# A change to a kernel

A Trainium2 kernel in Tile for eight cores. Each change is traced through the code before it is run; then its result is given, and at the end why.

## The inputs

From the reference program:

~~~python
kernel_name = 'mk_xattn_ffn_d1_seqx_r4_092552'
~~~

The reference program's inputs, by name, type and shape, before any split over the cores:

~~~text
x: bfloat16 [4, 512, 512]
ctx_1024: bfloat16 [4, 512, 256]
L0_xattn_Wq: bfloat16 [128, 256]
L0_xattn_bq: bfloat16 [128]
L0_xattn_Wk: bfloat16 [128, 256]
L0_xattn_bk: bfloat16 [128]
L0_ffn_ln1_w: bfloat16 [512]
L0_ffn_ln2_w: bfloat16 [512]
L0_ffn_wq: bfloat16 [512, 2048]
L0_ffn_wk: bfloat16 [512, 2048]
L0_ffn_wv: bfloat16 [512, 2048]
L0_ffn_wo: bfloat16 [2048, 512]
L0_ffn_gate_w: bfloat16 [16, 512]
L0_ffn_eg_w: bfloat16 [16, 352, 512]
L0_ffn_eu_w: bfloat16 [16, 352, 512]
L0_ffn_ed_w: bfloat16 [16, 512, 352]
L0_ffn_sg_w: bfloat16 [704, 512]
L0_ffn_su_w: bfloat16 [704, 512]
L0_ffn_sd_w: bfloat16 [512, 704]
~~~

## The kernel

This version passes the check below.

~~~python
import contextlib
import numpy as np
from concourse import bass, mybir
from concourse.libnrt import (
    PhysicalAddress,
    get_dma_mask_from_physical,
    logical_to_physical_core_id,
)
F32 = mybir.dt.float32
F16 = mybir.dt.float16
BF16 = mybir.dt.bfloat16
I32 = mybir.dt.int32
AF = mybir.ActivationFunctionType
ALU = mybir.AluOpType
AX = mybir.AxisListType
P = 128
NH = 8
NE = 8
I = 352
I_START = (0, 128, 224)
BATCH = ("core_a", "core_b")
def input_shard_spec():
    return {
        "x": (BATCH, None, None),
        "ctx_1024": (BATCH, None, None),
        "L0_ffn_wq": (None, "hbm"),
        "L0_ffn_wk": (None, "hbm"),
        "L0_ffn_wv": (None, "hbm"),
        "L0_ffn_wo": ("hbm", None),
        "L0_ffn_eg_w": ("hbm", None, None),
        "L0_ffn_eu_w": ("hbm", None, None),
        "L0_ffn_ed_w": ("hbm", None, None),
        "L0_ffn_sg_w": ("hbm", None),
        "L0_ffn_su_w": ("hbm", None),
        "L0_ffn_sd_w": (None, "hbm"),
    }
def phys(logical, node):
    return logical_to_physical_core_id(logical, node, trn_type="TRN2")
def route(arm, rank):
    dst = phys(arm.logical - arm.logical % 8 + rank, arm.node_id_4)
    pa = PhysicalAddress.from_phys(dst)
    return dict(pid=pa.pnc, routing_id=pa.rid, dma_engine_mask=get_dma_mask_from_physical(arm.pa.phys, dst))
def kernel(tc, ins, outs):
    nc = tc.nc
    V, S, G, T, SP = nc.vector, nc.scalar, nc.gpsimd, nc.tensor, nc.sync
    W = {k.replace("L0_ffn_", "").replace("L0_xattn_", "xa_"): v for k, v in ins.items()}
    out = outs[0]
    with (
        tc.tile_pool(name="const", bufs=1) as cp,
        tc.tile_pool(name="weights", bufs=1) as wp,
        tc.tile_pool(name="acts", bufs=1) as ap,
        tc.tile_pool(name="work", bufs=2) as kp,
        tc.psum_pool(name="mm", bufs=6) as mm,
        tc.psum_pool(name="acc", bufs=1) as accp,
    ):
        def bank(shape, dt=F32):
            return mm.tile(shape, dt, name="bank", tag="bank")
        stack = contextlib.ExitStack()
        E = mybir.EngineType
        stack.enter_context(tc.manual_schedule(engines={E.PE, E.Pool, E.DVE, E.Activation, E.SP}))
        xaw = cp.tile([P, 2, 256], BF16, name="xaw", tag="ln2")
        S.dma_start(out=xaw[:, 0], in_=W["xa_Wq"][:, :])
        S.dma_start(out=xaw[:, 1], in_=W["xa_Wk"][:, :])
        ctxT = ap.tile([P, 2, 512], BF16, name="ctxT")
        SP.dma_start_transpose(out=ctxT[:], in_=W["ctx_1024"][0])
        x_sb = ap.tile([P, 4, 512], BF16, name="x_sb")
        for c in range(2):
            SP.dma_start(out=x_sb[:, 2 * c:2 * c + 2],
                         in_=W["x"][0, c * 256:(c + 1) * 256].rearrange("(t p) d -> p t d", p=P))
        xab = cp.tile([P, 2], BF16, name="xab")
        with nc.allow_non_contiguous_dma(reason="bias columns"):
            G.dma_start(out=xab[:, 0:1], in_=W["xa_bq"][:].rearrange("(p o) -> p o", o=1))
            G.dma_start(out=xab[:, 1:2], in_=W["xa_bk"][:].rearrange("(p o) -> p o", o=1))
        xT = ap.tile([P, 4, 512], BF16, name="xT", tag="xnT")
        SP.dma_start_transpose(out=xT[:], in_=W["x"][0])
        ln1 = cp.tile([P, 512], BF16, name="ln1")
        SP.dma_start(out=ln1[:], in_=W["ln1_w"][:].partition_broadcast(P))
        wqkv = []
        for j, nm in enumerate(("wq", "wk", "wv")):
            t = wp.tile([P, 4, 1024], BF16, name=nm)
            SP.dma_start(out=t[:], in_=W[nm].rearrange("(k p) n -> p k n", p=P))
            wqkv.append(t)
        gateT = wp.tile([P, 4, 16], BF16, name="gateT")
        SP.dma_start_transpose(out=gateT[:], in_=W["gate_w"][:, :])
        ln2 = cp.tile([P, 512], BF16, name="ln2", tag="ln2")
        wo = wp.tile([P, 8, 512], BF16, name="wo")
        gT, uT, dT = [], [], []
        for j in range(3):
            n = 1 if j == 0 else 4
            g = wp.tile([P, 4, n * I], BF16, name=f"gT{j}")
            u = wp.tile([P, 4, n * I], BF16, name=f"uT{j}")
            d = wp.tile([P, 3, n * 512], BF16, name=f"dT{j}")
            if j == 0:
                src = (W["sg_w"][:, :], W["su_w"][:, :], W["sd_w"][:, :])
            else:
                es = slice(4 * j - 4, 4 * j)
                src = tuple(W[k][es].rearrange("e a b -> (e a) b") for k in ("eg_w", "eu_w", "ed_w"))
            if j == 2:
                SP.dma_start(out=ln2[:], in_=W["ln2_w"][:].partition_broadcast(P))
                SP.dma_start(out=wo[:], in_=W["wo"].rearrange("(k p) n -> p k n", p=P))
            SP.dma_start_transpose(out=d[:, 2:3], in_=src[2][:, 224:352])
            SP.dma_start_transpose(out=d[:, 0:2], in_=src[2][:, 0:256])
            SP.dma_start_transpose(out=g[:], in_=src[0])
            SP.dma_start_transpose(out=u[:], in_=src[1])
            gT.append(g), uT.append(u), dT.append(d)
        def clear_overlap(j):
            G.memset(dT[j][0:32, 2, :], 0.0)
        def expert(e):
            if e is None:
                return gT[0], uT[0], dT[0], 0, 0
            j, o = e // 4 + 1, e % 4
            return gT[j], uT[j], dT[j], o * I, o * 512
        dummy = kp.tile([P, 512], BF16, name="dummy", tag="prob1", bufs=3)
        V.memset(dummy[:], 0.0)
        def keep_warm(n):
            ps = bank([P, 512])
            for _ in range(n):
                T.matmul(ps[:], lhsT=dummy[:, :P], rhs=dummy[:], start=True, stop=True)
        keep_warm(7)
        id16 = cp.tile([P, P], F16, name="id16")
        idb = cp.tile([P, P], BF16, name="idb")
        mask = cp.tile([P, P], BF16, name="mask")
        for t in (idb, id16):
            G.memset(t[:], 0.0)
            G.affine_select(out=t[:], in_=t[:], compare_op=ALU.not_equal, fill=1.0, base=0,
                            pattern=[[-1, P]], channel_multiplier=1)
        half_id = cp.tile([P, P], F16, name="half_id")
        G.tensor_scalar(out=half_id[:], in0=id16[:], scalar1=0.5, scalar2=None, op0=ALU.mult)
        mhalf = cp.tile([P, 8], F32, name="mhalf")
        G.memset(mhalf[:, 0:4], -0.5)
        G.memset(mhalf[:, 4:8], 0.5)
        xawT = kp.tile([P, 2, 2, P], BF16, name="xawT", tag="prob0", bufs=3)
        ps = bank([P, 2, 2, P], BF16)
        for j in range(2):
            for c in range(2):
                T.transpose(ps[:, j, c], xaw[:, j, c * P:(c + 1) * P], idb[:])
        V.tensor_copy(xawT[:, 0], ps[:, 0])
        S.copy(xawT[:, 1], ps[:, 1])
        xabf = cp.tile([P, 2], F32, name="xabf")
        V.tensor_copy(xabf[:], xab[:])
        stat = ap.tile([P, 4, 2], F32, name="stat")
        def x_stats(t):
            bs = kp.tile([P, 6], F32, name="bs")
            V.bn_stats(out=bs[:], in_=x_sb[:, t])
            V.bn_aggr(out=stat[:, t], in_=bs[:])
        qk = ap.tile([P, 2, 512], F16, name="qk")
        for j in range(2):
            ps = bank([P, 512])
            for c in range(2):
                T.matmul(ps[:], lhsT=xawT[:, j, c], rhs=ctxT[:, c], start=c == 0, stop=c == 1)
            if j:
                V.tensor_scalar(out=qk[:, j], in0=ps[:], scalar1=xabf[:, j:j + 1], scalar2=None, op0=ALU.add)
            else:
                S.activation(out=qk[:, j], in_=ps[:], func=AF.Identity, bias=xabf[:, j:j + 1], scale=1.0)
        keep_warm(4)
        att = ap.tile([P, 4, 512], F16, name="att")
        sts, eps = [], []
        for m in range(4):
            ps = bank([P, 512])
            T.matmul(ps[:], lhsT=qk[:, 0, m * P:(m + 1) * P], rhs=qk[:, 1], start=True, stop=True)
            st = kp.tile([P, 3], F32, name="xa_st", bufs=4)
            sts.append(st), eps.append(ps)
        keep_warm(8)
        x_stats(0)
        for m in range(4):
            V.tensor_reduce(out=sts[m][:, 0:1], in_=eps[m][:], axis=AX.X, op=ALU.max, negate=True)
            S.activation(out=att[:, m], in_=eps[m][:], func=AF.Exp, bias=sts[m][:, 0:1], scale=1.0,
                         accum_out=sts[m][:, 1:2])
            if m == 1:
                x_stats(1)
        base = ap.tile([P, 4], F32, name="base")
        sig = ap.tile([P, 4], F32, name="sig")
        rstd = ap.tile([P, 4], F32, name="rstd")
        diag = kp.tile([P, 4, P], F16, name="diag", tag="prob1", bufs=3)
        def x_std(c):
            cs = slice(2 * c, 2 * c + 2)
            V.tensor_scalar(out=base[:, cs], in0=stat[:, cs, 1], scalar1=1e-5, scalar2=None, op0=ALU.add)
            G.tensor_tensor(out=sig[:, cs], in0=base[:, cs], in1=mhalf[:, 4:6], op=ALU.pow)
        def x_diag(c):
            for t in range(2 * c, 2 * c + 2):
                V.tensor_scalar(out=diag[:, t], in0=id16[:], scalar1=sig[:, t:t + 1], scalar2=None, op0=ALU.mult)
        x_std(0)
        attT = ap.tile([P, 4, 512], F16, name="attT")
        tps = [bank([P, 2, 512], F16) for _ in range(2)]
        for m in range(4):
            V.reciprocal(sts[m][:, 2:3], sts[m][:, 1:2])
            V.tensor_scalar(out=att[:, m], in0=att[:, m], scalar1=sts[m][:, 2:3], scalar2=None, op0=ALU.mult)
            for k in range(4):
                T.transpose(tps[k // 2][:, k % 2, m * P:(m + 1) * P], att[:, m, k * P:(k + 1) * P], id16[:])
            if m == 1:
                x_stats(2)
        x_diag(0)
        for k in range(4):
            (S.copy if k % 2 else V.tensor_copy)(attT[:, k], tps[k // 2][:, k % 2])
        x_stats(3)
        x_std(1)
        G.tensor_tensor(out=rstd[:], in0=base[:], in1=mhalf[:, 0:4], op=ALU.pow)
        x1ps = []
        for t in range(4):
            ps = bank([P, 512]) if t < 2 else accp.tile([P, 512], F32, name=f"acc{t % 2}")
            for k in range(4):
                T.matmul(ps[:], lhsT=xT[:, k, t * P:(t + 1) * P], rhs=attT[:, k], start=k == 0, stop=False)
            if t == 2:
                x_diag(1)
            T.matmul(ps[:], lhsT=diag[:, t], rhs=x_sb[:, t], start=False, stop=True)
            x1ps.append(ps)
        eps11 = ap.tile([P, 4], F32, name="eps11")
        eps5 = ap.tile([P, 4], F32, name="eps5")
        shift = ap.tile([P, 4], F32, name="shift")
        V.tensor_scalar(out=eps11[:], in0=base[:], scalar1=1e-11, scalar2=None, op0=ALU.mult)
        V.tensor_scalar(out=eps5[:], in0=base[:], scalar1=1e-5, scalar2=None, op0=ALU.mult)
        V.scalar_tensor_tensor(out=shift[:], in0=stat[:, :, 0], scalar=-1.0, in1=rstd[:], op0=ALU.mult, op1=ALU.mult)
        G.memset(mask[:], 0.0)
        G.affine_select(out=mask[:], in_=mask[:], compare_op=ALU.is_ge, fill=-1e9, base=0,
                        pattern=[[-1, P]], channel_multiplier=1)
        ones = cp.tile([P, P], F16, name="ones")
        tri = cp.tile([P, P], F16, name="tri")
        G.memset(ones[:], 1.0)
        G.affine_select(out=tri[:], in_=ones[:], compare_op=ALU.is_ge, fill=0.0, base=0,
                        pattern=[[1, P]], channel_multiplier=-1)
        iota_i = kp.tile([P, P], I32, name="iota_i", tag="qT", bufs=3)
        iota = cp.tile([P, P], F16, name="iota")
        G.iota(iota_i[:], pattern=[[1, P]], base=1, channel_multiplier=0)
        G.tensor_copy(iota[:], iota_i[:])
        x1 = ap.tile([P, 4, 512], F16, name="x1")
        y = ap.tile([P, 4, 512], F16, name="y")
        hT = ap.tile([P, 4, 512], F16, name="hT", tag="att")
        stat2 = ap.tile([P, 4, 2], F32, name="stat2")
        f1 = ap.tile([P, 4], F32, name="f1")
        t2 = ap.tile([P, 4], F32, name="t2")
        h1s = {}
        def norm1_stat(t):
            bs = kp.tile([P, 6], F32, name="bs")
            V.bn_stats(out=bs[:], in_=x1ps[t][:])
            V.bn_aggr(out=stat2[:, t], in_=bs[:])
        def norm1_f(c):
            cs = slice(2 * c, 2 * c + 2)
            V.scalar_tensor_tensor(out=t2[:, cs], in0=stat2[:, cs, 1], scalar=1.0 + 1e-6, in1=eps11[:, cs],
                                   op0=ALU.mult, op1=ALU.add)
            G.tensor_tensor(out=f1[:, cs], in0=t2[:, cs], in1=mhalf[:, 0:2], op=ALU.pow)
        def norm1_h(c):
            h = h1s[c] = kp.tile([P, 2, 512], F16, name="h", tag="h2", bufs=2)
            nb = kp.tile([P, 1], F32, name="nb")
            t = 2 * c + 1
            V.scalar_tensor_tensor(out=nb[:], in0=stat2[:, t, 0:1], scalar=-1.0, in1=f1[:, t:t + 1],
                                   op0=ALU.mult, op1=ALU.mult)
            S.activation(out=y[:, t], in_=x1ps[t][:], func=AF.Identity, bias=nb[:], scale=f1[:, t:t + 1])
            V.tensor_scalar(out=y[:, t - 1], in0=x1ps[t - 1][:], scalar1=stat2[:, t - 1, 0:1],
                            scalar2=f1[:, t - 1:t], op0=ALU.subtract, op1=ALU.mult)
            for i in range(2):
                V.tensor_tensor(out=h[:, i], in0=y[:, 2 * c + i], in1=ln1[:], op=ALU.mult)
        def norm1_trans(c):
            ps = bank([P, 4, 256], F16)
            for i in range(2):
                for k in range(4):
                    T.transpose(ps[:, k, i * P:(i + 1) * P], h1s[c][:, i, k * P:(k + 1) * P], id16[:])
            cols = slice(c * 256, (c + 1) * 256)
            V.tensor_copy(hT[:, 0:2, cols], ps[:, 0:2])
            S.copy(hT[:, 2:4, cols], ps[:, 2:4])
        def norm1_res(c):
            cs = slice(2 * c, 2 * c + 2)
            for t in range(2 * c, 2 * c + 2):
                if t % 2:
                    S.activation(out=x1[:, t], in_=x1ps[t][:], func=AF.Identity, bias=shift[:, t:t + 1],
                                 scale=rstd[:, t:t + 1])
                else:
                    V.tensor_scalar(out=x1[:, t], in0=x1ps[t][:], scalar1=rstd[:, t:t + 1],
                                    scalar2=shift[:, t:t + 1], op0=ALU.mult, op1=ALU.add)
            rs = kp.tile([P, 2], F32, name="rs")
            G.tensor_tensor(out=rs[:], in0=stat2[:, cs, 1], in1=eps5[:, cs], op=ALU.add)
            G.tensor_tensor(out=rs[:], in0=rs[:], in1=mhalf[:, 0:2], op=ALU.pow)
            G.tensor_tensor(out=rs[:], in0=rs[:], in1=t2[:, cs], op=ALU.mult)
            G.tensor_tensor(out=rs[:], in0=rs[:], in1=f1[:, cs], op=ALU.mult)
            for i, t in enumerate(range(2 * c, 2 * c + 2)):
                G.tensor_scalar(out=y[:, t], in0=y[:, t], scalar1=rs[:, i:i + 1], scalar2=None, op0=ALU.mult)
        norm1_stat(0)
        norm1_stat(1)
        norm1_f(0)
        norm1_stat(2)
        norm1_h(0)
        norm1_trans(0)
        norm1_stat(3)
        norm1_f(1)
        kT = ap.tile([P, NH, 512], F16, name="kT")
        v = ap.tile([P, 4, 1024], F16, name="v")
        sendb = ap.tile([P, 4, 512], F16, name="sendb", tag="xnT")
        iscale = float(1.0 / np.sqrt(np.float32(128)))
        qTs, probs, aos, aoTs = {}, {}, {}, {}
        def v_proj(t, n):
            ps = bank([P, 512])
            for k in range(4):
                T.matmul(ps[:], lhsT=hT[:, k, t * P:(t + 1) * P],
                         rhs=wqkv[2][:, k, n * 512:(n + 1) * 512], start=k == 0, stop=k == 3)
            (S.copy if n else V.tensor_copy)(v[:, t, n * 512:(n + 1) * 512], ps[:])
        def st_proj(c, hd):
            tok = slice(c * 256, (c + 1) * 256)
            ps = bank([P, 2, 256])
            for j in range(2):
                for k in range(4):
                    T.matmul(ps[:, j], lhsT=wqkv[j][:, k, hd * P:(hd + 1) * P], rhs=hT[:, k, tok],
                             start=k == 0, stop=k == 3)
            qT = kp.tile([P, 256], F16, name="qT", bufs=3)
            S.mul(qT[:], ps[:, 0], iscale)
            S.copy(kT[:, hd, tok], ps[:, 1])
            qTs[c, hd] = qT
        sums = {}
        def st_score(c, hd):
            qT = qTs.pop((c, hd))
            for i in range(2):
                q0, n = (2 * c + i) * P, (2 * c + i + 1) * P
                ps = bank([P, 512])
                T.matmul(ps[:, :n], lhsT=qT[:, i * P:(i + 1) * P], rhs=kT[:, hd, :n], start=True, stop=False)
                T.matmul(ps[:, q0:n], lhsT=idb[:], rhs=mask[:], start=False, stop=True)
                p = kp.tile([P, 512], F16, name="prob", tag=f"prob{i}", bufs=3)
                st = kp.tile([P, 3], F32, name="at_st", bufs=6)
                V.tensor_reduce(out=st[:, 0:1], in_=ps[:, :n], axis=AX.X, op=ALU.max, negate=True)
                S.activation(out=p[:, :n], in_=ps[:, :n], func=AF.Exp, bias=st[:, 0:1], scale=1.0, accum_out=st[:, 1:2])
                probs[c, hd, i] = p
                sums[c, hd, i] = st
        def st_norm(c, hd):
            for i in range(2):
                n = (2 * c + i + 1) * P
                p, st = probs[c, hd, i], sums.pop((c, hd, i))
                V.reciprocal(st[:, 2:3], st[:, 1:2])
                V.tensor_scalar(out=p[:, :n], in0=p[:, :n], scalar1=st[:, 2:3], scalar2=None, op0=ALU.mult)
        def st_trans(c, hd):
            nk = 2 * c + 2
            ps = bank([P, 4, 256], F16)
            for i in range(2):
                for j in range(2 * c + i + 1):
                    T.transpose(ps[:, j, i * P:(i + 1) * P], probs[c, hd, i][:, j * P:(j + 1) * P], id16[:])
            pT = kp.tile([P, 4, 256], F16, name="pT", bufs=2)
            V.tensor_copy(pT[:, 0:nk - 1], ps[:, 0:nk - 1])
            S.copy(pT[:, nk - 1, P:], ps[:, nk - 1, P:])
            probs[c, hd] = pT
        def st_av(c, hd):
            nk = 2 * c + 2
            pT = probs.pop((c, hd))
            if hd == 0:
                aoTs[c] = ap.tile([P, NH, 256], F16, name="aoT")
            if hd % 2 == 0:
                aos[c] = bank([P, 2, 256])
            ao = aos[c]
            for j in range(nk):
                q0 = P if j == nk - 1 else 0
                T.matmul(ao[:, hd % 2, q0:], lhsT=v[:, j, hd * P:(hd + 1) * P], rhs=pT[:, j, q0:],
                         start=j == 0, stop=j == nk - 1)
            if hd % 2:
                S.copy(aoTs[c][:, hd - 1:hd + 1], ao[:])
        def out_proj(c):
            for i in range(2):
                ps = accp.tile([P, 512], F32, name=f"acc{i}")
                for hd in range(NH):
                    T.matmul(ps[:], lhsT=aoTs[c][:, hd, i * P:(i + 1) * P], rhs=wo[:, hd], start=hd == 0, stop=hd == NH - 1)
                (S.copy if i else V.tensor_copy)(sendb[:, 2 * c + i], ps[:])
        half = V.snap(V.partition_id() % 2)
        recvb = ap.tile([P, 4, 512], F16, name="recvb")
        G.memset(recvb[:], 0.0)
        h2T = ap.tile([P, 2, 4, 256], F16, name="h2T", tag="x_sb")
        fin = ap.tile([P, 4, 512], BF16, name="fin", tag="att")
        prec = ap.tile([P, 2, 512], BF16, name="prec", tag="ctxT")
        own = ap.tile([P, 2, 512], BF16, name="own", tag="qk")
        G.memset(prec[:], 0.0)
        selWT = [kp.tile([P, NE, 256], F16, name="selWT0", bufs=1),
                 ap.tile([P, NE, 256], F16, name="selWT1", tag="attT")]
        moe = ap.tile([P, 4096], BF16, name="moe", tag="kT")
        hmid = ap.tile([P, 4096], BF16, name="hmid", tag="v")
        hbuf = [hmid[:, 384 * n:384 * n + 384] for n in range(10)] + [moe[:, 2048 + 384 * n:2432 + 384 * n] for n in range(2)]
        xg = [wp.tile([P, 4, 2, 512], F16, name="xg0", tag="wq"),
              None]
        h2s, cwls, posms = {}, {}, {}
        sy, x2s, r2s = {}, {}, {}
        def norm2_pre(c):
            for t in range(2 * c, 2 * c + 2):
                sy[t] = kp.tile([P, 512], F32, name=f"x2_{t % 2}", bufs=1)
                G.tensor_tensor(out=sy[t][:], in0=sendb[:, t], in1=y[:, t], op=ALU.add)
        def norm2_sum(c):
            ms = kp.tile([P, 2], F32, name="ms")
            h2s[c] = kp.tile([P, 2, 512], F16, name="h2", bufs=2)
            for i, t in enumerate(range(2 * c, 2 * c + 2)):
                V.tensor_tensor(out=sy[t][:], in0=sy[t][:], in1=recvb[:, t], op=ALU.add)
                S.activation(out=h2s[c][:, i], in_=sy[t][:], func=AF.Square, accum_out=ms[:, i:i + 1])
            r = r2s[c] = kp.tile([P, 2], F32, name="r_x2")
            rt = kp.tile([P, 2], F32, name="r_t")
            G.tensor_scalar(out=rt[:], in0=ms[:], scalar1=1.0 / 512, scalar2=1e-6, op0=ALU.mult, op1=ALU.add)
            G.tensor_tensor(out=r[:], in0=rt[:], in1=mhalf[:, 0:2], op=ALU.pow)
        def norm2_h(c):
            for i, t in enumerate(range(2 * c, 2 * c + 2)):
                V.scalar_tensor_tensor(out=h2s[c][:, i], in0=sy[t][:], scalar=r2s[c][:, i:i + 1], in1=ln2[:],
                                       op0=ALU.mult, op1=ALU.mult)
            for t in range(2 * c, 2 * c + 2):
                G.tensor_tensor(out=x1[:, t], in0=x1[:, t], in1=sy[t][:], op=ALU.add)
        def norm2_trans(c):
            ps = bank([P, 4, 256], F16)
            for i in range(2):
                for k in range(4):
                    T.transpose(ps[:, k, i * P:(i + 1) * P], h2s[c][:, i, k * P:(k + 1) * P], id16[:])
            S.copy(h2T[:, c], ps[:])
        msks, cwhs, wsl = {}, {}, {}
        counts = cp.tile([1, 2, NE], I32, name="counts")
        most = cp.tile([1, 1], I32, name="most")
        def router(c):
            msk = msks[c] = kp.tile([P, 2, NE], F16, name="msk")
            lg = bank([P, 2, 16])
            for i in range(2):
                for k in range(4):
                    T.matmul(lg[:, i], lhsT=h2T[:, c, k, i * P:(i + 1) * P], rhs=gateT[:, k], start=k == 0, stop=k == 3)
            top = kp.tile([P, 2, 8], F32, name="top")
            ex = kp.tile([P, 2, 16], F32, name="ex")
            cw = kp.tile([P, 2, 16], F32, name="cw")
            sm = kp.tile([P, 2, 2], F32, name="sm")
            nm = kp.tile([P, 2], F32, name="nm")
            cwl = cwls[c] = kp.tile([P, 2, NE], F32, name="cwl")
            cwhs[c] = kp.tile([P, 2, NE], F16, name="cwh")
            for i in range(2):
                V.max(out=top[:, i], in_=lg[:, i])
            V.tensor_scalar(out=nm[:], in0=top[:, :, 0], scalar1=-1.0, scalar2=None, op0=ALU.mult)
            for i in range(2):
                S.activation(out=ex[:, i], in_=lg[:, i], func=AF.Exp, bias=nm[:, i:i + 1], scale=1.0)
                V.scalar_tensor_tensor(out=cw[:, i], in0=lg[:, i], scalar=top[:, i, 5:6], in1=ex[:, i],
                                       op0=ALU.is_ge, op1=ALU.mult, accum_out=sm[:, i, 0:1])
            V.reciprocal(sm[:, :, 1], sm[:, :, 0])
            for i in range(2):
                V.tensor_scalar(out=cwl[:, i], in0=cw[:, i, bass.ds(half * NE, NE)], scalar1=sm[:, i, 1:2], scalar2=None,
                                op0=ALU.mult)
            V.tensor_scalar(out=msk[:], in0=cwl[:], scalar1=0.0, scalar2=None, op0=ALU.is_gt)
        def router_pos(c):
            posm = posms[c] = kp.tile([P, 2, NE], F32, name="posm")
            pp = bank([P, 3, NE])
            for i in range(3):
                for a in range(min(i + 1, 2)):
                    T.matmul(pp[:, i], lhsT=(tri if a == i else ones)[:], rhs=msks[c][:, a],
                             start=a == 0, stop=a == min(i, 1))
            V.tensor_tensor(out=posm[:], in0=pp[:, 0:2], in1=msks[c][:], op=ALU.mult)
            V.tensor_copy(counts[:, c], pp[0:1, 2])
            V.tensor_copy(cwhs[c][:], cwls[c][:])
        def select(c, gr):
            if gr == 0:
                sels[c] = kp.tile([P, 2, NE, P], F16, name="sel", bufs=2)
            for i in range(2):
                for e in range(4 * gr, 4 * gr + 4):
                    V.tensor_scalar(out=sels[c][:, i, e], in0=iota[:], scalar1=posms[c][:, i, e:e + 1], scalar2=None,
                                    op0=ALU.is_equal)
        def gather(c, gr):
            for k in range(4):
                ps = bank([P, 512])
                for i in range(2):
                    T.matmul(ps[:], lhsT=h2s[c][:, i, k * P:(k + 1) * P],
                             rhs=sels[c][:, i, 4 * gr:4 * gr + 4].rearrange("p e s -> p (e s)"),
                             start=i == 0, stop=i == 1)
                (V.tensor_copy if k == 1 else S.copy)(xg[c][:, k, gr], ps[:])
        def scatter(c, gr):
            if gr == 0:
                wsl[c] = kp.tile([P, NE], F32, name="wsl")
            ps = bank([P, 4, 256], F16)
            for e in range(4):
                for i in range(2):
                    T.transpose(ps[:, e, i * P:(i + 1) * P], sels[c][:, i, 4 * gr + e], id16[:])
            S.copy(selWT[c][:, 4 * gr:4 * gr + 4], ps[:])
            ps = bank([P, 4])
            for e in range(4):
                for i in range(2):
                    T.matmul(ps[:, e:e + 1], lhsT=sels[c][:, i, 4 * gr + e], rhs=cwhs[c][:, i, 4 * gr + e:4 * gr + e + 1],
                             start=i == 0, stop=i == 1)
            V.tensor_copy(wsl[c][:, 4 * gr:4 * gr + 4], ps[:])
        sels = {}
        accs = {}
        def glu(dst, g, u, a, b):
            t = kp.tile([P, 512], F32, name="tanh", bufs=2)
            t = t[:, :a * b].rearrange("p (a b) -> p a b", a=a)
            S.activation(out=t, in_=g, func=AF.Tanh, scale=0.5)
            V.scalar_tensor_tensor(out=t, in0=t, scalar=1.0, in1=g, op0=ALU.add, op1=ALU.mult)
            V.scalar_tensor_tensor(out=dst, in0=t, scalar=0.5, in1=u, op0=ALU.mult, op1=ALU.mult)
        sh = {}
        def shared_up(c, part):
            wt = gT[0] if part == 0 else uT[0]
            if part == 0:
                sh[c] = [bank([P, 2, 256]) for _ in range(2)]
            else:
                sh[c].append(bank([P, 2, 256]))
            b1 = sh[c][1]
            dst = (sh[c][2 * part][:, 0], sh[c][2 * part][:, 1], b1[:, part])
            for it, i0 in enumerate(I_START):
                for k in range(4):
                    T.matmul(dst[it], lhsT=wt[:, k, i0:i0 + P], rhs=h2T[:, c, k], start=k == 0, stop=k == 3)
            if part:
                hh = moe[:, 3328:4096].rearrange("p (t n) -> p t n", t=3)
                glu(hh[:, 0:2], sh[c][0][:], sh[c][2][:], 2, 256)
                glu(hh[:, 2:3], b1[:, 0:1], b1[:, 1:2], 1, 256)
                hhs[c] = hh
        def shared_down(c, cols):
            d = dT[0]
            n = cols.stop - cols.start
            ps = accs[c, cols.start] = [accp.tile([P, n], F32, name=f"acc{i}") if cols.start == 0 else bank([P, n])
                                        for i in range(2)]
            for i in range(2):
                for it in range(3):
                    T.matmul(ps[i][:], lhsT=hhs[c][:, it, i * P:(i + 1) * P], rhs=d[:, it, cols],
                             start=it == 0, stop=False)
        hhs, ys = {}, {}
        def ex_up(c, e):
            g, u, d, io, do = expert(e)
            gp, up = bank([P, 3, P]), bank([P, 3, P])
            for wt, dst in ((g, gp), (u, up)):
                for it, i0 in enumerate(I_START):
                    for k in range(4):
                        T.matmul(dst[:, it], lhsT=wt[:, k, io + i0:io + i0 + P],
                                 rhs=xg[c][:, k, e // 4, (e % 4) * P:(e % 4 + 1) * P], start=k == 0, stop=k == 3)
            hh = hbuf[(c * NE + e) % 12].rearrange("p (t n) -> p t n", t=3)
            glu(hh, gp[:], up[:], 3, P)
            hhs[c, e] = hh
        ny = [0]
        def ex_down(c, e, cols):
            _, _, d, _, do = expert(e)
            n = cols.stop - cols.start
            ps = bank([P, n])
            for it in range(3):
                T.matmul(ps[:], lhsT=hhs[c, e][:, it], rhs=d[:, it, do + cols.start:do + cols.stop],
                         start=it == 0, stop=it == 2)
            o = 512 * (ny[0] % 4)
            ny[0] += 1
            ys[c, e, cols.start] = moe[:, o:o + n]
            S.mul(ys[c, e, cols.start], ps[:], wsl[c][:, e:e + 1])
        def ex_combine(c, e, cols):
            for i in range(2):
                T.matmul(accs[c, cols.start][i][:], lhsT=selWT[c][:, e, i * P:(i + 1) * P], rhs=ys[c, e, cols.start],
                         start=False, stop=False)
        def residual(c, cols):
            for i in range(2):
                T.matmul(accs[c, cols.start][i][:], lhsT=half_id[:], rhs=x1[:, 2 * c + i, cols], start=False, stop=True)
        items = [(c, hd) for c in range(2) for hd in range(NH)]
        extra = {
            0: lambda: (v_proj(0, 0), norm1_h(1)),
            1: lambda: (v_proj(1, 0), norm1_res(0)),
            2: lambda: (norm1_trans(1), clear_overlap(0)),
            3: lambda: (v_proj(0, 1), norm1_res(1)),
            4: lambda: v_proj(1, 1),
            5: lambda: v_proj(2, 0),
            6: lambda: v_proj(3, 0),
            7: lambda: v_proj(2, 1),
            8: lambda: (v_proj(3, 1), clear_overlap(1), clear_overlap(2)),
            12: lambda: norm2_sum(0),
            13: lambda: norm2_h(0),
            14: lambda: norm2_trans(0),
            15: lambda: router(0),
            16: lambda: (router_pos(0), shared_up(0, 0)),
            17: lambda: (shared_up(0, 1), select(0, 0)),
        }
        def attention(steps):
            for s in steps:
                for lag, stage in ((0, st_proj), (1, st_score), (2, st_trans), (1, st_norm), (3, st_av)):
                    if 0 <= s - lag < len(items):
                        stage(*items[s - lag])
                if s in extra:
                    extra[s]()
        attention(range(0, 12))
        out_proj(0)
        with tc.collective(replica_groups=[list(range(8))], sems=2, shared_outs=[recvb[:]]) as cc:
            def exchange(c):
                cs = slice(2 * c, 2 * c + 2)
                for arm in tc.SwitchCoreId([mybir.EngineType.Pool], n=512):
                    cc.remote_dma(recvb[:, cs], sendb[:, cs], remote_sem=cc.sems[c], **route(arm, (arm.logical % 8) ^ 1))
                norm2_pre(c)
                cc.wait_inc(cc.sems[c], 16, acquire=[recvb[:, cs]], expected_ns=4000)
            exchange(0)
            attention(range(12, 19))
            out_proj(1)
            exchange(1)
        xg[1] = wp.tile([P, 4, 2, 512], F16, name="xg1", tag="wo")
        gath = [wp.tile([P, 8, 512], BF16, name=f"gath{c}", tag=t) for c, t in enumerate(("wk", "wv"))]
        COLS = slice(0, 512), slice(0, 256), slice(256, 512)
        select(0, 1)
        gather(0, 0)
        shared_down(0, COLS[0])
        gather(0, 1)
        hooks = {
            0: lambda: (scatter(0, 0), norm2_sum(1), scatter(0, 1)),
            1: lambda: norm2_h(1),
            2: lambda: norm2_trans(1),
            3: lambda: router(1),
            4: lambda: (router_pos(1), select(1, 0)),
            5: lambda: (select(1, 1), gather(1, 0), most_count()),
            6: lambda: gather(1, 1),
            7: lambda: (load_count(), scatter(1, 0)),
            8: lambda: scatter(1, 1),
            9: lambda: (tc.mark_branch_hint_location("overflow", hint='LikelyTaken', engines=(E.PE, E.DVE, E.Activation)), shared_up(1, 0), shared_up(1, 1)),
        }
        count = []
        def most_count():
            V.tensor_reduce(out=most[:], in_=counts[:].rearrange("p c e -> p (c e)"), axis=AX.X, op=ALU.max)
        def load_count():
            count.append(nc.values_load(most[0:1, 0:1], engines=(E.PE, E.DVE, E.Activation), min_val=0, max_val=256))
        def overflow():
            with tc.If(count[0] > P, label="overflow"):
                for c in range(2):
                    for e in range(NE):
                        overflow_expert(c, e)
        def overflow_expert(c, e):
            g, u, d, io, do = expert(e)
            over = kp.tile([P, 2], F32, name="over")
            V.tensor_scalar(out=over[:], in0=posms[c][:, :, e], scalar1=-float(P), scalar2=None, op0=ALU.add)
            sel = kp.tile([P, 2, P], F16, name="sel_o", tag="qT", bufs=3)
            for i in range(2):
                V.tensor_scalar(out=sel[:, i], in0=iota[:], scalar1=over[:, i:i + 1], scalar2=None, op0=ALU.is_equal)
            ps = bank([P, 4, P])
            for k in range(4):
                for i in range(2):
                    T.matmul(ps[:, k], lhsT=h2s[c][:, i, k * P:(k + 1) * P], rhs=sel[:, i], start=i == 0, stop=i == 1)
            xo = kp.tile([P, 4, P], F16, name="xg_o", tag="prob0", bufs=3)
            V.tensor_copy(xo[:], ps[:])
            wps = bank([P, 1])
            for i in range(2):
                T.matmul(wps[:], lhsT=sel[:, i], rhs=cwhs[c][:, i, e:e + 1], start=i == 0, stop=i == 1)
            w = kp.tile([P, 1], F32, name="w_o")
            V.tensor_copy(w[:], wps[:])
            tps = bank([P, 2, P], F16)
            for i in range(2):
                T.transpose(tps[:, i], sel[:, i], id16[:])
            selT = kp.tile([P, 2, P], F16, name="selT_o", tag="qT", bufs=3)
            V.tensor_copy(selT[:], tps[:])
            gp, up = bank([P, 3, P]), bank([P, 3, P])
            for wt, dst in ((g, gp), (u, up)):
                for it, i0 in enumerate(I_START):
                    for k in range(4):
                        T.matmul(dst[:, it], lhsT=wt[:, k, io + i0:io + i0 + P], rhs=xo[:, k], start=k == 0, stop=k == 3)
            hh = kp.tile([P, 3, P], BF16, name="hh_o", tag="prob1", bufs=3)
            glu(hh[:], gp[:], up[:], 3, P)
            ps = bank([P, 512])
            for it in range(3):
                T.matmul(ps[:], lhsT=hh[:, it], rhs=d[:, it, do:do + 512], start=it == 0, stop=it == 2)
            yo = kp.tile([P, 512], BF16, name="y_o", tag="prob0", bufs=3)
            S.mul(yo[:], ps[:], w[:])
            for i in range(2):
                ps = bank([P, 512])
                T.matmul(ps[:], lhsT=selT[:, i], rhs=yo[:], start=True, stop=True)
                t = 2 * c + i
                V.scalar_tensor_tensor(out=x1[:, t], in0=ps[:], scalar=2.0, in1=x1[:, t], op0=ALU.mult, op1=ALU.add)
        work = [(c, e) for c in range(2) for e in range(NE)]
        def experts(steps):
            for s in steps:
                if s < len(work):
                    ex_up(*work[s])
                if 0 <= s - 1 < len(work):
                    c, e = work[s - 1]
                    ex_down(c, e, COLS[c])
                if 0 <= s - 3 < len(work):
                    c, e = work[s - 3]
                    if (c, e) == (1, 0):
                        shared_down(1, COLS[1])
                    ex_combine(c, e, COLS[c])
                if s in hooks:
                    hooks[s]()
        experts(range(0, 11))
        overflow()
        residual(0, COLS[0])
        for c in range(2):
            G.memset(gath[c][:], 0.0)
        with tc.collective(replica_groups=[list(range(8))], sems=6, stream="out",
                           shared_outs=[prec[:], gath[0][:], gath[1][:]]) as cc:
            def finish(n):
                c, cols = (0, 1, 1)[n], COLS[n]
                for i, t in enumerate(range(2 * c, 2 * c + 2)):
                    (S.copy if i else V.tensor_copy)(fin[:, t, cols], accs[c, cols.start][i][:])
                for arm in tc.SwitchCoreId([mybir.EngineType.Pool], n=512):
                    r = arm.logical % 8
                    t = 2 * c + 1 - r % 2
                    cc.remote_dma(prec[:, c:c + 1, cols], fin[:, t:t + 1, cols], remote_sem=cc.sems[n], **route(arm, r ^ 1))
                cc.wait_inc(cc.sems[n], 16, acquire=[prec[:, c:c + 1, cols]], expected_ns=3000)
                V.tensor_tensor(out=own[:, c:c + 1, cols], in0=fin[:, bass.ds(2 * c + half, 1), cols],
                                in1=prec[:, c:c + 1, cols], op=ALU.add)
                for arm in tc.SwitchCoreId([mybir.EngineType.Pool], n=512):
                    r = arm.logical % 8
                    cc.remote_dma(gath[c][:, r:r + 1, cols], own[:, c:c + 1, cols], remote_sem=cc.sems[3 + n], **route(arm, 0))
                    if r == 0:
                        total = sum(
                            bin(get_dma_mask_from_physical(phys(arm.logical + q, arm.node_id_4), arm.pa.phys)).count("1")
                            for q in range(8)
                        )
                        cc.wait_inc(cc.sems[3 + n], total, acquire=[gath[c][:, :, cols]])
                for hf in range(2):
                    SP.dma_start(
                        out=out.rearrange("b (c h p) d -> c h p b d", c=2, h=2)[c, hf][:, :, cols],
                        in_=gath[c].rearrange("p (b h) d -> p h b d", h=2)[:, hf][:, :, cols])
            finish(0)
            experts(range(11, 19))
            residual(1, COLS[1])
            finish(1)
            for s in range(NE + 2):
                if s < NE:
                    ex_down(1, s, COLS[2])
                if s == 1:
                    shared_down(1, COLS[2])
                if s >= 2:
                    ex_combine(1, s - 2, COLS[2])
            residual(1, COLS[2])
            stack.close()
            finish(2)
~~~

## The check

Each version is built for the chip and then run in the instruction-level simulator with its race detector on. The run must end, and the outputs must be finite and agree with the reference within bounds. A version can fail by a data race, a semaphore race, a deadlock, NaN or inf, wrong values, a read of memory that it has not written, or a refusal by the build. The simulator fills memory that was never written with NaN and refuses most reads of bytes that still belong to an earlier tile. Tile gives a tile its slot at its first write; tiles of one tag take their slots in the order in which the code first writes them, while other ready work may be reordered; a deadlock over slots is found when the kernel is built.

## Change 1, to the kernel above

~~~diff
--- before.py
+++ after.py
@@ -161,13 +161,10 @@
             st = kp.tile([P, 3], F32, name="xa_st", bufs=4)
             sts.append(st), eps.append(ps)
         keep_warm(8)
-        x_stats(0)
         for m in range(4):
             V.tensor_reduce(out=sts[m][:, 0:1], in_=eps[m][:], axis=AX.X, op=ALU.max, negate=True)
             S.activation(out=att[:, m], in_=eps[m][:], func=AF.Exp, bias=sts[m][:, 0:1], scale=1.0,
                          accum_out=sts[m][:, 1:2])
-            if m == 1:
-                x_stats(1)
         base = ap.tile([P, 4], F32, name="base")
         sig = ap.tile([P, 4], F32, name="sig")
         rstd = ap.tile([P, 4], F32, name="rstd")
@@ -179,7 +176,6 @@
         def x_diag(c):
             for t in range(2 * c, 2 * c + 2):
                 V.tensor_scalar(out=diag[:, t], in0=id16[:], scalar1=sig[:, t:t + 1], scalar2=None, op0=ALU.mult)
-        x_std(0)
         attT = ap.tile([P, 4, 512], F16, name="attT")
         tps = [bank([P, 2, 512], F16) for _ in range(2)]
         for m in range(4):
@@ -187,29 +183,29 @@
             V.tensor_scalar(out=att[:, m], in0=att[:, m], scalar1=sts[m][:, 2:3], scalar2=None, op0=ALU.mult)
             for k in range(4):
                 T.transpose(tps[k // 2][:, k % 2, m * P:(m + 1) * P], att[:, m, k * P:(k + 1) * P], id16[:])
-            if m == 1:
-                x_stats(2)
-        x_diag(0)
+        x_stats(0)
         for k in range(4):
             (S.copy if k % 2 else V.tensor_copy)(attT[:, k], tps[k // 2][:, k % 2])
-        x_stats(3)
-        x_std(1)
-        G.tensor_tensor(out=rstd[:], in0=base[:], in1=mhalf[:, 0:4], op=ALU.pow)
-        x1ps = []
+        x_stats(1)
+        x_std(0)
+        x1ps = [bank([P, 512]) if t < 2 else accp.tile([P, 512], F32, name=f"acc{t % 2}") for t in range(4)]
         for t in range(4):
-            ps = bank([P, 512]) if t < 2 else accp.tile([P, 512], F32, name=f"acc{t % 2}")
             for k in range(4):
-                T.matmul(ps[:], lhsT=xT[:, k, t * P:(t + 1) * P], rhs=attT[:, k], start=k == 0, stop=False)
-            if t == 2:
-                x_diag(1)
-            T.matmul(ps[:], lhsT=diag[:, t], rhs=x_sb[:, t], start=False, stop=True)
-            x1ps.append(ps)
+                T.matmul(x1ps[t][:], lhsT=xT[:, k, t * P:(t + 1) * P], rhs=attT[:, k], start=k == 0, stop=False)
+            if t % 2:
+                if t == 1:
+                    x_stats(2)
+                else:
+                    x_std(1)
+                    G.tensor_tensor(out=rstd[:], in0=base[:], in1=mhalf[:, 0:4], op=ALU.pow)
+                x_diag(t // 2)
+                if t == 1:
+                    x_stats(3)
+                for a in range(t - 1, t + 1):
+                    T.matmul(x1ps[a][:], lhsT=diag[:, a], rhs=x_sb[:, a], start=False, stop=True)
         eps11 = ap.tile([P, 4], F32, name="eps11")
         eps5 = ap.tile([P, 4], F32, name="eps5")
         shift = ap.tile([P, 4], F32, name="shift")
-        V.tensor_scalar(out=eps11[:], in0=base[:], scalar1=1e-11, scalar2=None, op0=ALU.mult)
-        V.tensor_scalar(out=eps5[:], in0=base[:], scalar1=1e-5, scalar2=None, op0=ALU.mult)
-        V.scalar_tensor_tensor(out=shift[:], in0=stat[:, :, 0], scalar=-1.0, in1=rstd[:], op0=ALU.mult, op1=ALU.mult)
         G.memset(mask[:], 0.0)
         G.affine_select(out=mask[:], in_=mask[:], compare_op=ALU.is_ge, fill=-1e9, base=0,
                         pattern=[[-1, P]], channel_multiplier=1)
@@ -235,6 +231,7 @@
             V.bn_aggr(out=stat2[:, t], in_=bs[:])
         def norm1_f(c):
             cs = slice(2 * c, 2 * c + 2)
+            V.tensor_scalar(out=eps11[:, cs], in0=base[:, cs], scalar1=1e-11, scalar2=None, op0=ALU.mult)
             V.scalar_tensor_tensor(out=t2[:, cs], in0=stat2[:, cs, 1], scalar=1.0 + 1e-6, in1=eps11[:, cs],
                                    op0=ALU.mult, op1=ALU.add)
             G.tensor_tensor(out=f1[:, cs], in0=t2[:, cs], in1=mhalf[:, 0:2], op=ALU.pow)
@@ -250,15 +247,17 @@
             for i in range(2):
                 V.tensor_tensor(out=h[:, i], in0=y[:, 2 * c + i], in1=ln1[:], op=ALU.mult)
         def norm1_trans(c):
-            ps = bank([P, 4, 256], F16)
-            for i in range(2):
+            for i in range(2):
+                ps = bank([P, 4, P], F16)
                 for k in range(4):
-                    T.transpose(ps[:, k, i * P:(i + 1) * P], h1s[c][:, i, k * P:(k + 1) * P], id16[:])
-            cols = slice(c * 256, (c + 1) * 256)
-            V.tensor_copy(hT[:, 0:2, cols], ps[:, 0:2])
-            S.copy(hT[:, 2:4, cols], ps[:, 2:4])
+                    T.transpose(ps[:, k], h1s[c][:, i, k * P:(k + 1) * P], id16[:])
+                t = 2 * c + i
+                (V.tensor_copy if i else S.copy)(hT[:, :, t * P:(t + 1) * P], ps[:])
         def norm1_res(c):
             cs = slice(2 * c, 2 * c + 2)
+            V.tensor_scalar(out=eps5[:, cs], in0=base[:, cs], scalar1=1e-5, scalar2=None, op0=ALU.mult)
+            V.scalar_tensor_tensor(out=shift[:, cs], in0=stat[:, cs, 0], scalar=-1.0, in1=rstd[:, cs],
+                                   op0=ALU.mult, op1=ALU.mult)
             for t in range(2 * c, 2 * c + 2):
                 if t % 2:
                     S.activation(out=x1[:, t], in_=x1ps[t][:], func=AF.Identity, bias=shift[:, t:t + 1],
@@ -378,7 +377,7 @@
             ms = kp.tile([P, 2], F32, name="ms")
             h2s[c] = kp.tile([P, 2, 512], F16, name="h2", bufs=2)
             for i, t in enumerate(range(2 * c, 2 * c + 2)):
-                V.tensor_tensor(out=sy[t][:], in0=sy[t][:], in1=recvb[:, t], op=ALU.add)
+                G.tensor_tensor(out=sy[t][:], in0=sy[t][:], in1=recvb[:, t], op=ALU.add)
                 S.activation(out=h2s[c][:, i], in_=sy[t][:], func=AF.Square, accum_out=ms[:, i:i + 1])
             r = r2s[c] = kp.tile([P, 2], F32, name="r_x2")
             rt = kp.tile([P, 2], F32, name="r_t")
@@ -386,7 +385,7 @@
             G.tensor_tensor(out=r[:], in0=rt[:], in1=mhalf[:, 0:2], op=ALU.pow)
         def norm2_h(c):
             for i, t in enumerate(range(2 * c, 2 * c + 2)):
-                V.scalar_tensor_tensor(out=h2s[c][:, i], in0=sy[t][:], scalar=r2s[c][:, i:i + 1], in1=ln2[:],
+                G.scalar_tensor_tensor(out=h2s[c][:, i], in0=sy[t][:], scalar=r2s[c][:, i:i + 1], in1=ln2[:],
                                        op0=ALU.mult, op1=ALU.mult)
             for t in range(2 * c, 2 * c + 2):
                 G.tensor_tensor(out=x1[:, t], in0=x1[:, t], in1=sy[t][:], op=ALU.add)
@@ -396,7 +395,7 @@
                 for k in range(4):
                     T.transpose(ps[:, k, i * P:(i + 1) * P], h2s[c][:, i, k * P:(k + 1) * P], id16[:])
             S.copy(h2T[:, c], ps[:])
-        msks, cwhs, wsl = {}, {}, {}
+        msks, cwhs, wsl, routing = {}, {}, {}, {}
         counts = cp.tile([1, 2, NE], I32, name="counts")
         most = cp.tile([1, 1], I32, name="most")
         def router(c):
@@ -415,8 +414,13 @@
             for i in range(2):
                 V.max(out=top[:, i], in_=lg[:, i])
             V.tensor_scalar(out=nm[:], in0=top[:, :, 0], scalar1=-1.0, scalar2=None, op0=ALU.mult)
+            routing[c] = lg, top, ex, cw, sm
             for i in range(2):
                 S.activation(out=ex[:, i], in_=lg[:, i], func=AF.Exp, bias=nm[:, i:i + 1], scale=1.0)
+        def router_weights(c):
+            lg, top, ex, cw, sm = routing[c]
+            msk, cwl = msks[c], cwls[c]
+            for i in range(2):
                 V.scalar_tensor_tensor(out=cw[:, i], in0=lg[:, i], scalar=top[:, i, 5:6], in1=ex[:, i],
                                        op0=ALU.is_ge, op1=ALU.mult, accum_out=sm[:, i, 0:1])
             V.reciprocal(sm[:, :, 1], sm[:, :, 0])
@@ -483,11 +487,11 @@
             for it, i0 in enumerate(I_START):
                 for k in range(4):
                     T.matmul(dst[it], lhsT=wt[:, k, i0:i0 + P], rhs=h2T[:, c, k], start=k == 0, stop=k == 3)
-            if part:
-                hh = moe[:, 3328:4096].rearrange("p (t n) -> p t n", t=3)
-                glu(hh[:, 0:2], sh[c][0][:], sh[c][2][:], 2, 256)
-                glu(hh[:, 2:3], b1[:, 0:1], b1[:, 1:2], 1, 256)
-                hhs[c] = hh
+        def shared_glu(c):
+            b1 = sh[c][1]
+            hh = hhs[c] = moe[:, 3328:4096].rearrange("p (t n) -> p t n", t=3)
+            glu(hh[:, 0:2], sh[c][0][:], sh[c][2][:], 2, 256)
+            glu(hh[:, 2:3], b1[:, 0:1], b1[:, 1:2], 1, 256)
         def shared_down(c, cols):
             d = dT[0]
             n = cols.stop - cols.start
@@ -541,10 +545,10 @@
             8: lambda: (v_proj(3, 1), clear_overlap(1), clear_overlap(2)),
             12: lambda: norm2_sum(0),
             13: lambda: norm2_h(0),
-            14: lambda: norm2_trans(0),
-            15: lambda: router(0),
-            16: lambda: (router_pos(0), shared_up(0, 0)),
-            17: lambda: (shared_up(0, 1), select(0, 0)),
+            15: lambda: norm2_trans(0),
+            16: lambda: (router(0), shared_up(0, 0), shared_up(0, 1)),
+            17: lambda: router_weights(0),
+            18: lambda: router_pos(0),
         }
         def attention(steps):
             for s in steps:
@@ -569,6 +573,8 @@
         xg[1] = wp.tile([P, 4, 2, 512], F16, name="xg1", tag="wo")
         gath = [wp.tile([P, 8, 512], BF16, name=f"gath{c}", tag=t) for c, t in enumerate(("wk", "wv"))]
         COLS = slice(0, 512), slice(0, 256), slice(256, 512)
+        shared_glu(0)
+        select(0, 0)
         select(0, 1)
         gather(0, 0)
         shared_down(0, COLS[0])
@@ -577,13 +583,13 @@
             0: lambda: (scatter(0, 0), norm2_sum(1), scatter(0, 1)),
             1: lambda: norm2_h(1),
             2: lambda: norm2_trans(1),
-            3: lambda: router(1),
+            3: lambda: (router(1), router_weights(1)),
             4: lambda: (router_pos(1), select(1, 0)),
             5: lambda: (select(1, 1), gather(1, 0), most_count()),
             6: lambda: gather(1, 1),
             7: lambda: (load_count(), scatter(1, 0)),
             8: lambda: scatter(1, 1),
-            9: lambda: (tc.mark_branch_hint_location("overflow", hint='LikelyTaken', engines=(E.PE, E.DVE, E.Activation)), shared_up(1, 0), shared_up(1, 1)),
+            9: lambda: (tc.mark_branch_hint_location("overflow", hint='LikelyTaken', engines=(E.PE, E.DVE, E.Activation)), shared_up(1, 0), shared_up(1, 1), shared_glu(1)),
         }
         count = []
         def most_count():
~~~

### Trace

1. Hunks in order.
 - `x_stats(0..3)`, `x_std`, `x_diag` move later. They touch `stat`, `base`, `sig`, `diag` (tag `prob1`), `bs`.
 - `x1ps` becomes a list allocated up front: two `bank` slots plus `acc0`, `acc1`. The diag matmuls are issued in pairs.
 - `eps11` moves into `norm1_f(c)`; `eps5` and `shift` move into `norm1_res(c)`, by column slice.
 - `norm1_trans` uses two `[P, 4, P]` banks instead of one `[P, 4, 256]`.
 - The add in `norm2_sum` and the multiply in `norm2_h` move from Vector to Pool.
 - `router` splits off `router_weights`, passing tiles through `routing[c]`.
 - `shared_up` splits off `shared_glu`.
 - `extra` 14 to 18 are rearranged; `shared_glu(0)` and `select(0, 0)` run after `exchange(1)`. Hooks 3 and 9 call the split parts.

2. Statistics. Is any column read before it is written?
 - `x_stats(0)`, `x_stats(1)`, then `x_std(0)` writes `base[:, 0:2]` and `sig[:, 0:2]`.
 - At t=1: `x_stats(2)`, `x_diag(0)` reads `sig[:, 0:2]`, then `x_stats(3)`.
 - At t=3: `x_std(1)` reads `stat[:, 2:4]`, the full `rstd` pow reads `base[:, 0:4]`, and `x_diag(1)` reads `sig[:, 2:4]`.
 - Every read follows its write in program order, and Tile places the cross-engine waits.
 - Tag `prob1` still goes `dummy`, `diag`, then `prob`. The last use of `dummy`, in `keep_warm(8)`, comes before `x_diag(0)`.

3. Accumulation in `x1ps`. Two groups are now open at once: t=0 stays open while t=1 issues `start=k == 0`. Does the second start clear the first group's bits? The Trainium skill's PSUM page says the clear covers one 2 KiB bank over the quadrants written. Each `[P, 512]` F32 tile is exactly 2048 bytes, so each has its own bank. For t=0,1 these are two `bank` slots; for t=2,3 they are `acc0` and `acc1`. The final `start=False, stop=True` adds onto its own sums. No clash.

4. PE waits in that loop. At t=1 the PE needs `diag[:, 0:2]`, and Vector needs `sig` from Pool. Pool needs `base` from Vector's earlier `x_std(0)`. None of these waits on a later PE instruction. At t=3 the chain is the same with `x_std(1)`. No cycle.

5. Norm constants.
 - `norm1_f(0)` writes `eps11[:, 0:2]` just before reading it; `norm1_f(1)` does columns 2:4.
 - `norm1_res(c)` writes `eps5[:, cs]` and `shift[:, cs]` before the Identity activation, the Vector `x1` write and the Pool `rs` add that use those columns.
 - `rstd` and `base` are complete by then. Nothing else printed reads the three tiles.

6. `norm1_trans`. For c=0: i=0 writes `hT[:, :, 0:128]` on Scalar, i=1 writes 128:256 on Vector. For c=1: 256:384 and 384:512. All four k slices are covered. The F16 transposes write 128 contiguous elements at offsets that are multiples of 256 bytes, so every pair is an aligned word. Slots: `x1ps[0]` and `x1ps[1]` hold two of six until `norm1_res(0)` at step 1, so four remain. The two new banks fit and are freed by copies that wait on nothing later.

7. `norm2_sum` on Pool. Operands are `sy` (F32, SBUF) and `recvb` (F16, SBUF); Pool touches no PSUM. `norm2_pre` already makes a Pool add of F16 inputs into the same F32 tile. The `recvb[:, cs]` read comes after `cc.wait_inc(cc.sems[c], 16, acquire=[recvb[:, cs]])`: `exchange(0)` precedes step 12 and `exchange(1)` precedes hook 0. The read moves engines but stays behind the acquire, so no semaphore count changes.

8. `norm2_h` on Pool: `G.scalar_tensor_tensor` with F32 `sy`, an F32 `[P,1]` scalar `r2s`, BF16 `ln2` and F16 output. All are in SBUF, starting at partition 0. Is this instruction legal on Pool? The Trainium skill does not say; it describes Pool as doing elementwise work more slowly, with PSUM the stated prohibition. No printed line refuses it. This stays a residual risk. Inputs are ready: `r2s[c]` is written by Pool's `pow` and `sy` by the add. Pool instructions do not order the Q7 cores against each other, but Tile adds the waits for these accesses.

9. Pool queue against the other core. Pool order is: send 0, wait 0, `norm2_sum(0)`, `norm2_h(0)`, send 1, wait 1.
 - The new Pool work waits on Scalar's Square, which waits on Pool's earlier add.
 - Each core sends 0 before waiting for 0, and send 1 needs `out_proj(1)`.
 - `out_proj(1)` needs PE past steps 15 and 16, where `norm2_trans(0)` waits for `norm2_h(0)`, earlier on Pool than send 1.
 - No cycle. `sy` for c=1 (`bufs=1`) is first written in `norm2_pre(1)`, after the reads for c=0.

10. Router split. `routing[0]` holds `lg, top, ex, cw, sm`. `cw` and `sm` get their first write in `router_weights`, still c=0 before c=1. `cwls[c]` and `msks[c]` are set in `router` and read under those names. `router_pos(0)` at 18 follows the `msk` write at 17. `h2T[:, 0]` is written at 15 and read at 16. `range(12, 19)` includes 18.

11. PSUM slots of tag `bank`. Do the longer lives of `lg` and the three `sh[0]` banks exhaust six?
 - Step 16: `st_score` of head 7 (two banks) and `st_trans` of head 6 (one) are freed by Vector and Scalar instructions issued in that step. `st_av` of head 5 closes its `ao`. The extra then takes `lg`, `sh` twice, `sh` once: four held.
 - Step 17: `st_trans` of head 7 is the fifth; `st_av` of head 6 opens `ao`, at most the sixth. The transpose bank is freed by its copies. `router_weights(0)` then frees `lg`, leaving three `sh` and `ao`.
 - Step 18: head 7 frees `ao`; `router_pos(0)` takes one: four held.
 - `out_proj(1)` uses `acc0` and `acc1`, free since `norm1_res(1)` and the copies of `out_proj(0)`.
 - `shared_glu(0)` frees the three before `gather(0, 0)` needs banks.
 - The peak is six of six, and each needed release is ahead of its waiter. No deadlock.

12. `shared_up` groups. `b1[:, 0]` completes in part 0 before part 1 starts `b1[:, 1]` in the same bank. The start clears bits, not data, so the gate half survives for the later `shared_glu`.

13. `shared_glu(0)` writes `moe[:, 3328:4096]`, whose slot (tag `kT`) was last read by `st_score` at step 16, so the write is now later than before. `hhs[0]` is set before `shared_down(0, ...)`. `select(0, 0)` creates `sels[0]` before `select(0, 1)` and the gathers. `hhs`, `sels` and `sh` are bound before these calls. Hook 9 runs the split parts back to back, as the old body did.

14. Weighing. Arithmetic is preserved, every moved read has an earlier writer, and the slot peak of six is met without a cycle. The riskiest new access is the four-bank hold across steps 16 and 17, closed by `router_weights(0)` at 17 and `shared_glu(0)`. The remaining doubt is the build accepting `G.scalar_tensor_tensor`. The forecast is a pass, with refusal by the build as the runner-up.

Verdict before the run: it passes the check (chance of passing: 80 in 100).

### Result

The version was refused by the build.

~~~text
ValueError: I-1586: Engine Pool is invalid for TensorScalarPtr instruction. Must be DVE. A scalar_tensor_tensor runs only on the Vector engine (DVE), and the compiler refuses the program. Use nc.vector.scalar_tensor_tensor
~~~

## Trying a fix

Step 8 left exactly this open: the message's I-1586 is its `G.scalar_tensor_tensor` in `norm2_h`, built as TensorScalarPtr on Pool, which must be DVE. A repair has to issue it on `V`; splitting it into two Pool instructions could add an F16 rounding. No other printed line has the slip.

~~~diff
--- before.py
+++ after.py
@@ -386,5 +386,5 @@
         def norm2_h(c):
             for i, t in enumerate(range(2 * c, 2 * c + 2)):
-                G.scalar_tensor_tensor(out=h2s[c][:, i], in0=sy[t][:], scalar=r2s[c][:, i:i + 1], in1=ln2[:],
+                V.scalar_tensor_tensor(out=h2s[c][:, i], in0=sy[t][:], scalar=r2s[c][:, i:i + 1], in1=ln2[:],
                                        op0=ALU.mult, op1=ALU.mult)
             for t in range(2 * c, 2 * c + 2):
~~~

The patched line is the passing kernel's own, and the Pool add in `norm2_sum` stays. Vector now waits for Pool's `sy` and `r2s`, neither of which needs a later Vector instruction. The refusal may have hidden a slot deadlock: `lg`, three `sh` banks, a transpose bank and `ao` reach at most six of six, with every release ahead of its waiter. A pass is likely. Chance of passing: 88 in 100.

The patched version passed the check.

The run confirms that `V` in `norm2_h` cures the refusal and that no second fault stood behind it for the check; the patched version was not run on a chip. Besides the refused instruction, the patch gives up the move of the `norm2_h` multiply to Pool; the Pool add in `norm2_sum` and the rest of the change stay. The split into two Pool instructions, and its rounding, were not tried.

## Why change 1 failed

The rule that decides the case comes from the build's message: a `scalar_tensor_tensor` runs only on Vector. Its being elementwise, with all operands in SBUF, does not make it legal on Pool. Before the change `norm2_h` was protected by calling it on `V`, as every other printed call does. The Pool add that the change brings into `norm2_sum` is a `tensor_tensor`, a form Pool accepts.

On a chip. The build refuses this version, so no program exists and nothing reaches a chip.

The trace in hindsight. Step 8 found the right line and asked "Is this instruction legal on Pool?", then answered "No printed line refuses it. This stays a residual risk", and step 14 forecast a pass. The absence of a printed refusal was taken as near permission. The printed kernel gave a warning: its compute instructions on Pool are `tensor_tensor`, `tensor_scalar`, `memset`, `iota`, `affine_select` and `tensor_copy`, while every `scalar_tensor_tensor` was on `V`. That is evidence, not proof.

Step 9 is wrong in treating the receive as part of the Pool queue ("wait 0", "wait 1"). `cc.wait_inc` by default only declares a gain and holds no engine; later accesses of `recvb[:, cs]` wait. Pool is held instead at the `G.tensor_tensor` of `norm2_sum`, which reads `recvb[:, cs]`. For c=0 that add still stands before send 1, and it needs only the peer's send 0, so the finding of no cycle stands.

Step 11's peak of six banks caused no failure in the patched version, which keeps that order.

To carry over. When a change moves an instruction to another engine, check that exact instruction form on that engine. A `scalar_tensor_tensor` belongs on Vector only, even where Pool accepts `tensor_tensor` and `tensor_scalar` on the same SBUF operands.
